# A change to a kernel

A Trainium2 kernel in raw Bass. Each change is traced through the code before it is run; then its result is given, and at the end why.

## The inputs

From the reference program:

~~~python
kernel_name = 'mk_decoder_postln_d1_seqx_r4_838ca9'
~~~

The reference program's inputs, by name, type and shape:

~~~text
x: float32 [2, 512, 1024]
ctx_4096: float32 [2, 1024, 1024]
L0_attn_in_proj_w: float32 [1024, 4096]
L0_attn_conv_w: float32 [2048, 4]
L0_attn_conv_b: float32 [2048]
L0_attn_x_proj_w: float32 [96, 2048]
L0_attn_dt_proj_w: float32 [2048, 64]
L0_attn_dt_bias: float32 [2048]
L0_attn_A_log: float32 [2048, 16]
L0_attn_D_param: float32 [2048]
L0_attn_out_proj_w: float32 [1024, 2048]
L0_attn_dt_ln_w: float32 [64]
L0_attn_B_ln_w: float32 [16]
L0_attn_C_ln_w: float32 [16]
L0_xattn_Wq: float32 [1536, 1024]
L0_xattn_Wk: float32 [384, 1024]
L0_xattn_Wv: float32 [384, 1024]
L0_xattn_Wo: float32 [1024, 1536]
L0_ffn_w1: float32 [3584, 1024]
L0_ffn_w1_scale: float32 [28, 8]
L0_ffn_w3: float32 [3584, 1024]
L0_ffn_w3_scale: float32 [28, 8]
L0_ffn_w2: float32 [1024, 3584]
L0_ffn_w2_scale: float32 [8, 28]
~~~

## The kernel

This version passes the check below. Parts that the changes do not touch are left out, as marked.

~~~python
from contextlib import ExitStack
import numpy as np
import concourse.bass as bass
from concourse import mybir
F32 = mybir.dt.float32
F32R = mybir.dt.float32r
ALU = mybir.AluOpType
ACT = mybir.ActivationFunctionType
AX_X = mybir.AxisListType.X
P = 128
B, L, H = 2, 512, 1024
TOK = B * L
HT = H // P
DIN, NS, R, KC = 2048, 16, 64, 4
IT = DIN // P
E = R + 2 * NS
ZN = IT - 2
CTX = 1024
NH, KV, HD = 16, 4, 96
G = NH // KV
S = CTX + L
ST = S // P
QT = L // P
# ... lines 24 to 30 left out
class Phase:
    def __init__(self, nc):
        self.nc, self.banks, self.sems = nc, ExitStack(), []
    def bank(self, name, shape):
        return self.banks.enter_context(self.nc.psum_tensor(name, shape, F32))
    def sem(self, name):
        self.sems.append(self.nc.alloc_semaphore(name))
        return self.sems[-1]
# ... lines 39 to 44 left out
    def __init__(self, nc, phase, at=BASE):
        self.nc, self.phase, self.at = nc, phase, at
# ... lines 47 to 55 left out
def f32(ap):
    return ap.bitcast(F32)
def three_passes(nc, out, w_hi, w_lo, x_hi, x_lo, start, stop):
    nc.tensor.matmul(out, w_hi, x_hi, start=start, stop=False)
    nc.tensor.matmul(out, w_hi, x_lo, start=False, stop=False)
    return nc.tensor.matmul(out, w_lo, x_hi, start=False, stop=stop)
def mamba_in(nc, res, d):
    sb = Arena(nc, "in")
    def sem(n):
        return res.sem("in_" + n)
# ... lines 66 to 96 left out
    ps = [res.bank(f"in_ps{s}", [P, B, L]) for s in range(2)]
    ps_dt = [res.bank(f"in_ps_dt{s}", [P, B, L]) for s in range(2)]
    ps_xp, ps_ms = ps_dt[0][0:E], ps_dt[1][0:E]
    ps_x, ps_t = [ps_dt[0], ps_dt[1], ps[0]], ps[1]
# ... lines 101 to 354 left out
def mamba_scan(nc, res, d):
    sb = Arena(nc, "scan")
    def sem(n):
        return res.sem("scan_" + n)
    NIT = B * IT
    CG = 4
    CW = P // CG
    NB = NS // CG
    NK = NS // 2
    NP = NK * NIT
    SL, SG, SA = 4, 4, 3
# ... lines 366 to 368 left out
    TOKS = 256
    NCH = B * CTX // TOKS
    BPC = NSUM // NCH
# ... lines 372 to 391 left out
    kb = [sb(f"kb{s}", [P, TOKS]) for s in range(2)]
# ... lines 393 to 430 left out
    with nc.Block() as block:
        @block.sync
        def _(sp):
# ... lines 434 to 444 left out
            def store(it):
                sp.wait_ge(epi_done, it + 1)
                sp.dma_start(d["y"][it], yb[it % 2][:]).then_inc(y_st[it % 2], 16)
# ... lines 448 to 498 left out
        def _(act):
            def diagonal(it):
                nc.scalar.activation(d_diag[it % 2][:], ident[:], ACT.Copy, scale=d_p[:, it % IT:it % IT + 1]).then_inc(diag_done, 1)
            def store_keys(q):
                c, i = divmod(q, KF)
                b, at = divmod(c * TOKS, CTX)
# ... lines 505 to 533 left out
            for n in range(NP):
# ... lines 535 to 550 left out
                at = ps_a[n % SA]
                for h in range(2):
                    c = 2 * (k % 2) + h
                    e = 2 * k + h
                    nc.scalar.activation(at[:, h * L + h:(h + 1) * L], dt[it % 2][:, c, h:L], ACT.Exp,
                                         scale=a_neg[:, it % IT, e:e + 1]).then_inc(a_ready, 1)
# ... lines 557 to 581 left out
        def _(pool):
# ... lines 583 to 589 left out
            for n in range(NP):
# ... lines 591 to 598 left out
                nc.gpsimd.tensor_tensor(dbx[n % SL][:].rearrange("p (h l) -> p h l", h=2), u[it % 2][:, c:c + 2],
                                        b_bc[:, b, k // 2].unsqueeze(1).to_broadcast([P, 2, L]),
                                        ALU.mult).then_inc(dbx_ready, 1)
# ... lines 602 to 604 left out
        def _(pe):
# ... lines 606 to 636 left out
            for t in range(NSUM):
# ... lines 638 to 649 left out
                for c in range(CG):
                    h = c % 2
                    nc.tensor.matmul(ps_y[c * CW:(c + 1) * CW], sel[:], g[(2 * t + c // 2) % SG][:, h * L:(h + 1) * L],
                                     start=False, stop=m == NB - 1).then_inc(summed, 1)
                c, at = divmod(t, BPC)
# ... lines 655 to 661 left out
class Norm:
    def __init__(self, nc, res, phase, v, mean_w, eps, sq, std, rstd, ps_mean, ps_var, summed=False, shared=0, like=None):
        def sem(n):
            return res.sem(f"{phase}_ln_{n}")
# ... lines 666 to 704 left out
    def center_tile(self, dve, m):
        dve.wait_ge(self.mean_done, 1)
        self.nc.vector.tensor_tensor(self.tile(m), self.tile(m), self.ps_mean, ALU.subtract).then_inc(self.c_done, 1)
# ... lines 708 to 738 left out
    def scale(self, dve):
        dve.wait_ge(self.std_done, 1)
        self.nc.vector.reciprocal(self.rstd[:], self.std[:]).then_inc(self.rstd_done, 1)
# ... lines 742 to 744 left out
        for m in range(self.by_vector):
            self.nc.vector.tensor_tensor(self.tile(m), self.tile(m), self.rstd[:], ALU.mult).then_inc(self.out_done, 1)
    def pool(self, pool):
        pool.wait_ge(self.rstd_done, 1)
        pool.wait_ge(self.c_done, HT)
        for m in range(self.by_vector, HT):
            self.nc.gpsimd.tensor_tensor(self.tile(m), self.tile(m), self.rstd[:], ALU.mult).then_inc(self.out_pool, 1)
    def wait_tile(self, eng, m):
        if m < self.by_vector:
            eng.wait_ge(self.out_done, m + 1)
        else:
            eng.wait_ge(self.out_pool, m - self.by_vector + 1)
# ... lines 757 to 762 left out
def project_norm_qkv(nc, res, d):
    sb = Arena(nc, "mid")
    def sem(n):
        return res.sem("mid_" + n)
# ... lines 767 to 776 left out
    kb = [sb(f"kb{s}", [P, L]) for s in range(2)]
    vb = [sb(f"vb{s}", [P, KW]) for s in range(2)]
    qb = [sb(f"qb{s}", [P, B, L]) for s in range(2)]
# ... lines 780 to 800 left out
    ps = res.bank("mid_ps", [P, 8, L])
# ... lines 802 to 811 left out
    v_ld, h_ld = sem("v_ld"), sem("h_ld")
# ... lines 813 to 820 left out
    kv_hi_done, kv_lo_done = sem("kv_hi_done"), sem("kv_lo_done")
# ... lines 822 to 826 left out
    def steps(eng, body, between):
        for i, (first, last) in enumerate(((0, 3), (3, 5), (5, KT // 2 - 1))):
# ... lines 829 to 838 left out
        with eng.Fori(KT // 2 + 3, NSTEP // 2) as j:
            for s in range(2):
                body(2 * j + s, s)
# ... lines 842 to 846 left out
    with nc.Block() as block:
        @block.sync
        def _(sp):
# ... lines 850 to 866 left out
            for m in range(HT):
                if m % 4 == 0:
                    next_steps(5 + m // 4, 6 + m // 4)
                sp.dma_start(v[:, m], d["x_t"][m]).then_inc(v_ld, 16)
# ... lines 871 to 876 left out
            sp.wait_ge(kv_lo_done, 2)
            for s in range(2):
                sp.dma_start(wq[s][:], d["w_q"][s]).then_inc(wq_ld[s], 16)
            def store_q(m, s):
                sp.wait_ge(qb_done, m + 3)
                sp.dma_start(q_out[m], qb[s][:]).then_inc(q_st[s], 16)
# ... lines 883 to 896 left out
        def _(act):
            def step(n, s):
# ... lines 899 to 902 left out
                nc.scalar.activation(w_hi[s][:], w[s][:], ACT.Copy).then_inc(hi_done, 1)
                act.wait_ge(gated, n + 1)
                nc.scalar.activation(a_hi[s][:], a[s][:], ACT.Copy).then_inc(hi_done, 1)
            def split_w(b):
                act.wait_ge(wraw_ld[b], 16)
                nc.scalar.activation((wk_hi, wv_hi)[b][:], wraw[b][:], ACT.Copy).then_inc(kv_hi_done, 1)
            def split(q):
# ... lines 910 to 915 left out
                nc.scalar.activation(h_hi[q % 2][:], src, ACT.Copy).then_inc(h_hi_done, 1)
            def place(q):
                return (q // CC, q % CC * L) if q < B * CC else (q - B * CC, CTX)
            def keys(q):
                b, t0 = place(q)
                for i in range(KF):
# ... lines 922 to 925 left out
                    nc.scalar.activation(kb[n % 2][:], ps_k[:, n % 2], ACT.Copy).then_inc(kb_done, 1)
                    act.wait_ge(kb_done, n + 3)
                    act.dma_start(d["k"][b, i * P:(i + 1) * P, t0:t0 + L], kb[n % 2][:]).then_inc(k_st[n % 2], 16)
            def values(q):
                b, t0 = place(q)
                for i in range(VT):
                    if q == 2 and i in (1, 3):
                        ln[i // 2].root(act)
                    n = VT * q + i
                    act.wait_ge(v_mm, n + 1)
                    if n >= 2:
                        act.wait_ge(v_st[n % 2], 16 * (n // 2))
                    nc.scalar.activation(vb[n % 2][:], ps_v[:, n % 2, 0:KW], ACT.Copy).then_inc(vb_done, 1)
                    act.wait_ge(vb_done, n + 3)
                    act.dma_start(d["v"][b, :, :, t0 // P + i].rearrange("g p d -> p g d"),
                                  vb[n % 2][:].rearrange("p (g d) -> p g d", g=KV)).then_inc(v_st[n % 2], 16)
                    if q == 1:
                        half = HT // 2 * (i % 2)
                        ln[i // 2].squares(act, range(half, half + HT // 2))
            def split_wq(m, s):
                act.wait_ge(wq_ld[s], 16 * (m // 2) + 16)
                nc.scalar.activation(wq_hi[s][:], wq[s][:], ACT.Copy).then_inc(wq_hi_done, 1)
            def query(m, s):
                act.wait_ge(q_mm, m + 1)
                act.wait_ge(q_st[s], 16 * (m // 2))
                nc.scalar.activation(qb[s][:], ps_q[:, s], ACT.Copy).then_inc(qb_done, 1)
            for free in (kb_done, vb_done, qb_done):
                act.sem_inc(free, 2)
# ... lines 954 to 957 left out
            for q in range(NCH):
                if q >= B * CC:
                    keys(q)
                values(q)
# ... lines 962 to 972 left out
        def _(dve):
            def step(n, s):
                dve.wait_ge(hi_done, 2 * n + 1)
                nc.vector.tensor_tensor(w_lo[s][:], w[s][:], f32(w_hi[s][:]), ALU.subtract).then_inc(lo_done, 1)
                dve.wait_ge(hi_done, 2 * n + 2)
                nc.vector.tensor_tensor(a_lo[s][:], a[s][:], f32(a_hi[s][:]), ALU.subtract).then_inc(lo_done, 1)
            def split_w(b):
                dve.wait_ge(kv_hi_done, b + 1)
                nc.vector.tensor_tensor((wk_lo, wv_lo)[b][:], wraw[b][:], f32((wk_hi, wv_hi)[b][:]),
                                        ALU.subtract).then_inc(kv_lo_done, 1)
            def split(q):
                dve.wait_ge(h_hi_done, q + 1)
                src = h[:] if q < B * CC else latent(q)
                nc.vector.tensor_tensor(h_lo[q % 2][:], src, f32(h_hi[q % 2][:]), ALU.subtract).then_inc(h_lo_done, 1)
            def add(b):
                dve.wait_ge(used, KT * (b + 1) + 1)
                dve.wait_ge(v_ld, 16 * HT)
                for m in (range(HT), (2, 3, 0, 1, *range(4, HT)))[b]:
                    c = v[:, m, b * L:(b + 1) * L]
                    nc.vector.tensor_tensor(c, c, ps[:, m], ALU.add).then_inc(v_done, 1)
            def set_norm(b):
                if b == 0:
                    dve.wait_ge(kv_lo_done, 2)
# ... lines 996 to 1011 left out
            for b in range(B):
                ln[b].scale(dve)
                split(B * CC + b)
            with dve.Fori(0, QF // 2) as j:
                for s in range(2):
                    dve.wait_ge(wq_hi_done, 2 * j + s + 1)
                    nc.vector.tensor_tensor(wq_lo[s][:], wq[s][:], f32(wq_hi[s][:]), ALU.subtract).then_inc(wq_lo_done, 1)
        @block.gpsimd
        def _(pool):
            with pool.Fori(0, NSTEP // 2) as j:
                for s in range(2):
                    pool.wait_ge(silu_done, 2 * j + s + 1)
                    nc.gpsimd.tensor_tensor(a[s][:], a[s][:], gate[s][:], ALU.mult).then_inc(gated, 1)
        @block.tensor
        def _(pe):
            def step(n, s, start=False, stop=False):
                pe.wait_ge(lo_done, 2 * n + 2)
                for m in range(HT):
                    if start and n > 0:
                        pe.wait_ge(v_done, m + 1)
                    c = slice(m * P, (m + 1) * P)
                    last = three_passes(nc, ps[:, m], w_hi[s][:, c], w_lo[s][:, c], a_hi[s][:], a_lo[s][:], start, stop)
                last.then_inc(used, 1)
            def keys(q):
                s = q % 2
                pe.wait_ge(h_lo_done, q + 1)
                for i in range(KF):
                    n = KF * (q - B * CC) + i
                    pe.wait_ge(kb_done, n + 1)
                    c = slice(i * P, (i + 1) * P)
                    for k in range(HT):
                        last = three_passes(nc, ps_k[:, n % 2], wk_hi[:, k, c], wk_lo[:, k, c],
                                            h_hi[s][:, k], h_lo[s][:, k], k == 0, k == HT - 1)
                    last.then_inc(k_mm, 1)
            def values(q, part):
                s = q % 2
                pe.wait_ge(h_lo_done, q + 1)
                for i in part:
                    pe.wait_ge(vb_done, VT * q + i + 1)
                    c = slice(i * P, (i + 1) * P)
                    for k in range(HT):
                        last = three_passes(nc, ps_v[:, i % 2, 0:KW], h_hi[s][:, k, c], h_lo[s][:, k, c],
                                            wv_hi[:, k], wv_lo[:, k], k == 0, k == HT - 1)
                    last.then_inc(v_mm, 1)
            pe.sem_inc(used, 1)
# ... lines 1057 to 1065 left out
            pe.wait_ge(kv_lo_done, 2)
            values(0, range(VT))
            pe.wait_ge(v_done, B * HT)
            values(1, range(1))
            for b in range(B):
                ln[b].mean(pe)
            values(1, range(1, VT))
            values(2, [0])
            ln[0].variance(pe)
            values(2, [1, 2, 3])
            ln[1].variance(pe)
            for q in range(3, NCH):
                if q >= B * CC:
                    keys(q)
                values(q, range(VT))
            for b in range(B):
                pe.wait_ge(ln[b].std_done, 1)
            with pe.Fori(0, QF // 2) as j:
                for s in range(2):
                    pe.wait_ge(wq_lo_done, 2 * j + s + 1)
                    pe.wait_ge(qb_done, 2 * j + s + 1)
                    for b in range(B):
                        for k in range(HT):
                            last = three_passes(nc, ps_q[:, s, b], wq_hi[s][:, k], wq_lo[s][:, k],
                                                h_hi[b][:, k], h_lo[b][:, k], k == 0, k == HT - 1)
                    last.then_inc(q_mm, 1)
def attention(nc, res, d):
    sb = Arena(nc, "at")
    def sem(n):
        return res.sem("at_" + n)
    NHD = B * NH
    NW = B * KV
    SCALE = 1.0 / float(HD) ** 0.5
    NSL = 6
    NQ = 4
    LAG = 4
    NB1 = P - HD
# ... lines 1103 to 1114 stand in the diff
    neg_max = sb("neg_max", [P, QT, HD + 1], F32R)
    ident = sb("ident", [P, P])
    ident_r = sb("ident_r", [P, P], F32R)
# ... lines 1118 to 1347 stand in the diff
    NLB = 2 * HT
    sb = Arena(nc, "ff")
    def sem(n):
        return res.sem("ff_" + n)
    attn_at = Arena(nc, "ff_attn", sb.at)
    a_hi, a_lo = zip(*((attn_at(f"a_hi{b}", [P, KT, L], F32R), attn_at(f"a_lo{b}", [P, KT, L], F32R)) for b in range(B)))
    x_hi, x_lo = zip(*((sb(f"x_hi{b}", [P, HT, L], F32R), sb(f"x_lo{b}", [P, HT, L], F32R)) for b in range(B)))
    assert HT <= KT
    h_hi, h_lo = sb("h_hi", [P, CF, B, L], F32R), sb("h_lo", [P, CF, B, L], F32R)
    assert attn_at.at <= sb.at
    y = sb("y", [P, HT, TOK])
    wo_at = Arena(nc, "ff_wo", sb.at)
    wo = [wo_at(f"wo{s}", [P, KH, P]) for s in range(2)]
    wo_hi = [wo_at(f"wo_hi{s}", [P, KH, P], F32R) for s in range(2)]
    wo_lo = [wo_at(f"wo_lo{s}", [P, KH, P], F32R) for s in range(2)]
    w, w_hi, w_lo = [None] * 4, [None] * 4, [None] * 4
    for s in (1, 3, 0, 2):
        if s == 0:
            raw1 = Arena(nc, "ff_raw1", sb.at)("a_raw", [P, KT, L])
        w[s] = sb(f"w{s}", [P, HT, P])
        w_hi[s], w_lo[s] = sb(f"w_hi{s}", [P, HT, P], F32R), sb(f"w_lo{s}", [P, HT, P], F32R)
        assert s != 3 or wo_at.at <= sb.at
    raw_at = sb.at
    w2 = [sb(f"w2_{s}", [P, CF, P]) for s in range(2)]
    w2_hi = [sb(f"w2_hi{s}", [P, CF, P], F32R) for s in range(2)]
    w2_lo = [sb(f"w2_lo{s}", [P, CF, P], F32R) for s in range(2)]
    sg = sb("sg", [P, B, L])
    hf = sb("hf", [P, B, L])
    ps_y = [res.bank(f"ff_ps_y{s}", [P, B, L])[:] for s in range(2)]
    std, rstd = sb("std", [P, B, L]), sb("rstd", [P, B, L])
    raw0 = Arena(nc, "ff_raw0", raw_at)("a_raw", [P, KT, L])
    assert raw_at + 4 * KT * L <= sb.at and KT * L <= 2 * 3 * HT * P
    a_raw = (raw0, raw1)
    scales = [sb(f"scale{n}", [P, FT * HT]) for n in range(3)]
    mean_w, eps = sb("mean_w", [P, P]), sb("eps", [P, 2])
    def norm(name, b, mean_bank, var_bank, **how):
        one = slice(b, b + 1)
        return Norm(nc, res, name, y[:, :, b * L:(b + 1) * L], mean_w, eps, [sg[:, one], hf[:, one]], std[:, one],
                    rstd[:, one], mean_bank, var_bank, **how)
    ps_o = [ps_y[s][:, 0] for s in range(2)]
# ... lines 1388 to 1390 left out
    ps_g, ps_u = res.bank("ff_ps_g", [P, B, L]), res.bank("ff_ps_u", [P, B, L])
    a_ld = [[sem(f"a_ld{b}_{i}") for i in range(KT // 2)] for b in range(B)]
    wo_ld = [sem(f"wo_ld{s}") for s in range(2)]
    v_ld = [sem(f"v_ld{i}") for i in range(2)]
# ... lines 1395 to 1400 left out
    x_hi_done, x_lo_done = ([sem(f"x_{part}_done{b}") for b in range(B)] for part in ("hi", "lo"))
# ... lines 1402 to 1406 left out
    with nc.Block() as block:
        @block.sync
        def _(sp):
# ... lines 1410 to 1412 left out
            def load_a(b, pair):
                c = slice(2 * pair, 2 * pair + 2)
                sp.dma_start(a_raw[b][:, c], attn[c, :, b].rearrange("i p l -> p i l")).then_inc(a_ld[b][pair], 16)
            def load_v(i):
                c = slice(HT // 2 * i, HT // 2 * (i + 1))
                sp.dma_start(y[:, c], d["x1"][c].rearrange("m p t -> p m t")).then_inc(v_ld[i], 16)
# ... lines 1419 to 1465 left out
        def _(act):
            def split_w(f, e):
                for i in range(2):
# ... lines 1469 to 1471 left out
                    nc.scalar.activation(w_hi[2 * i + e][:], w[2 * i + e][:], ACT.Copy).then_inc(w_hi_done, 1)
            def split_w2(n, s):
                act.wait_ge(w2s_done, n + 1)
                act.wait_ge(y_mm, n)
                nc.scalar.activation(w2_hi[s][:], w2[s][:], ACT.Copy).then_inc(w2_hi_done, 1)
            def split_wo(n, s):
                act.wait_ge(wo_ld[s], 16 * (n // 2 + 1))
                nc.scalar.activation(wo_hi[s][:], wo[s][:], ACT.Copy).then_inc(wo_hi_done, 1)
            def split_x(b):
                for m in range(HT):
                    ln_x[b].wait_tile(act, m)
                    nc.scalar.activation(x_hi[b][:, m], y[:, m, b * L:(b + 1) * L], ACT.Copy).then_inc(x_hi_done[b], 1)
            def split_a(b, pair):
                c = slice(2 * pair, 2 * pair + 2)
                act.wait_ge(a_ld[b][pair], 16)
                nc.scalar.activation(a_hi[b][:, c], a_raw[b][:, c], ACT.Copy).then_inc(a_hi_done, 1)
# ... lines 1488 to 1506 left out
            for i in range(2):
                act.wait_ge(ws_done, i + 1)
                nc.scalar.activation(w_hi[2 * i][:], w[2 * i][:], ACT.Copy).then_inc(w_hi_done, 1)
# ... lines 1510 to 1513 left out
            def chunk(c, last=False):
                for f in range(CF):
# ... lines 1516 to 1526 left out
                    nc.scalar.activation(h_hi[:, f], hf[:], ACT.Copy).then_inc(h_hi_done, 1)
# ... lines 1528 to 1541 left out
        def _(dve):
            def scale_w(f, e):
                for i in range(2):
# ... lines 1545 to 1547 left out
                    nc.vector.tensor_tensor(w[slot][:], w[slot][:], sc, ALU.mult).then_inc(ws_done, 1)
            def rest_w(f, e):
                for i in range(2):
                    slot = 2 * i + e
                    dve.wait_ge(w_hi_done, 2 * f + i + 1)
                    nc.vector.tensor_tensor(w_lo[slot][:], w[slot][:], f32(w_hi[slot][:]),
                                            ALU.subtract).then_inc(w_lo_done, 1)
            def scale_w2(n, s):
                dve.wait_ge(w2_ld[s], 16 * (n // 2 + 1))
                sc = scales[2][:, bass.ds(n * CF, CF)].unsqueeze(2).to_broadcast([P, CF, P])
                nc.vector.tensor_tensor(w2[s][:], w2[s][:], sc, ALU.mult).then_inc(w2s_done, 1)
            def rest_w2(n, s):
                dve.wait_ge(w2_hi_done, n + 1)
                nc.vector.tensor_tensor(w2_lo[s][:], w2[s][:], f32(w2_hi[s][:]), ALU.subtract).then_inc(w2_lo_done, 1)
# ... lines 1562 to 1565 left out
            def split_wo(n, s):
                dve.wait_ge(wo_hi_done, n + 1)
                nc.vector.tensor_tensor(wo_lo[s][:], wo[s][:], f32(wo_hi[s][:]), ALU.subtract).then_inc(wo_lo_done, 1)
            def add_o(b, m, s):
                dve.wait_ge(wo_used, NLB * b + 2 * m + 2)
                c = ln_x[b].tile(m)
                nc.vector.tensor_tensor(c, c, ps_o[s].unsqueeze(1), ALU.add).then_inc(v_done, 1)
                dve.wait_ge(v_done, HT * b + m + 1)
                ln_x[b].add(dve, m)
            def split_x(b):
                for m in range(HT):
                    dve.wait_ge(x_hi_done[b], m + 1)
                    nc.vector.tensor_tensor(x_lo[b][:, m], y[:, m, b * L:(b + 1) * L], f32(x_hi[b][:, m]),
                                            ALU.subtract).then_inc(x_lo_done[b], 1)
            def split_a(b, pair):
                c = slice(2 * pair, 2 * pair + 2)
                dve.wait_ge(a_hi_done, KT // 2 * b + pair + 1)
                nc.vector.tensor_tensor(a_lo[b][:, c], a_raw[b][:, c], f32(a_hi[b][:, c]), ALU.subtract).then_inc(a_lo_done, 1)
            ln_x[0].constants()
            dve.sem_inc(y_done, 1)
# ... lines 1586 to 1592 left out
            for i, (first, last) in enumerate(((0, 2), (2, 3), (3, 4))):
                if i < 2:
                    dve.wait_ge(v_ld[i], 16)
# ... lines 1596 to 1620 left out
            def chunk(c, last=False):
                for f in range(CF):
# ... lines 1623 to 1633 left out
                    nc.vector.tensor_tensor(hf[:], sg[:], ps_u[:], ALU.mult).then_inc(hf_done, 1)
                    dve.wait_ge(h_hi_done, ff + 1)
                    nc.vector.tensor_tensor(h_lo[:, f], hf[:], f32(h_hi[:, f]), ALU.subtract).then_inc(h_lo_done, 1)
# ... lines 1637 to 1671 left out
        def _(pe):
# ... lines 1673 to 1697 left out
            for free in (g_mm, u_mm, y_mm):
                pe.sem_inc(free, 1)
# ... lines 1700 to 1742 left out
def decoder_layer(nc, d):
# ... lines 1744 to 1747 left out
    attn = d["attn"][1:].rearrange("(b h) e l -> b (h e) l", b=B).rearrange("b (i p) l -> i p b l", p=P)
    def phase(f, *args):
        res = Phase(nc)
# ... lines 1751 to 1804 left out
~~~

## The check

Each version is built for the chip and then run in the instruction-level simulator with its race detector on. The run must end, and the outputs must be finite and agree with the reference within bounds. A version can fail by a data race, a semaphore race, a deadlock, NaN or inf, wrong values, a read of memory that it has not written, or a refusal by the build. The simulator fills memory that was never written with NaN and refuses most reads of bytes that still belong to an earlier tile. The race detector takes semaphore waits and drains, with what follows from them, as order. Queue order serves between TensorE's matmuls and transposes, except in the row-tile case below; on another engine it does not order a compute instruction's write after an earlier compute instruction's read, whatever the distance. It also counts as data races, when nothing orders them, two engines on one PSUM bank and 32-partition quadrant, reads included; two matmuls from different row tiles of one tiling mode into one bank and quadrant; and two Pool instructions in which different Q7 cores both read or both write the same 16 partitions, the cores being counted from each operand's start partition. A wait on an engine's compute instruction covers its earlier compute instructions. Most reads of SBUF or PSUM bytes last written under another tensor's name are refused, padding included.

## Change 1, to the kernel above

~~~diff
--- before.py
+++ after.py
@@ -1103,12 +1103,12 @@
     k = sb("k", [HD, S])
     v = sb("v", [P, ST, HD])
     q = [sb(f"q{s}", [HD, L]) for s in range(2)]
-    k_hi = [sb(f"k_hi{s}", [HD + 1, S], F32R) for s in range(2)]
-    k_lo = [sb(f"k_lo{s}", [HD, S], F32R) for s in range(2)]
+    ka, kb, kc = ([sb(f"k{n}{s}", [P, S], F32R) for s in range(2)] for n in "abc")
+    qa, qb, qc = ([sb(f"q{n}{s}", [P, L], F32R) for s in range(NQ)] for n in "abc")
+    k_lo = sb("k_lo", [HD, S], F32R)
+    q_lo = [sb(f"q_lo{s}", [HD, L], F32R) for s in range(2)]
     v_hi = [sb(f"v_hi{s}", [P, ST, P], F32R) for s in range(2)]
     v_lo = [sb(f"v_lo{s}", [P, ST, P], F32R) for s in range(2)]
-    q_hi = [sb(f"q_hi{s}", [HD + 1, L], F32R) for s in range(NQ)]
-    q_lo = [sb(f"q_lo{s}", [HD, L], F32R) for s in range(NQ)]
     p = [sb(f"p{s}", [P, L]) for s in range(NSL)]
     p_hi = [sb(f"p_hi{s}", [P, L], F32R) for s in range(NSL)]
     p_lo = [sb(f"p_lo{s}", [P, L], F32R) for s in range(NSL)]
@@ -1118,230 +1118,294 @@
     rs = sb("rs", [P, L])
     on = [sb(f"on{s}", [HD, L]) for s in range(2)]
     NB = S // L
-    ps_mx = res.bank("at_ps_mx", [P, NB, L])
-    ps_s = [res.bank(f"at_ps_s{s}", [P, L]) for s in range(2)]
-    ps_o = [res.bank(f"at_ps_o{s}", [P, L]) for s in range(2)]
-    ps_t = res.bank("at_ps_t", [HD + 1, L])
+    ps = res.bank("at_ps", [P, 8, L])
+    ps_mx, ps_first = ps[:, 0:NB], ps[:, NB:2 * NB]
+    ps_s = [ps[:, NB + s] for s in range(2)]
+    ps_o = [ps[:, NB + 2 + s] for s in range(2)]
+    ps_t = ps[0:HD + 1, NB + 4]
     q_ld = [sem(f"q_ld{s}") for s in range(2)]
     on_st = [sem(f"on_st{s}") for s in range(2)]
-    id_ld, id_done, kv_ld = sem("id_ld"), sem("id_done"), sem("kv_ld")
-    set_done, pool_set, before_done = sem("set_done"), sem("pool_set"), sem("before_done")
-    kv_hi_done, kv_lo_done = sem("kv_hi_done"), sem("kv_lo_done")
+    id_ld, id_done, k_ld, v_ld = sem("id_ld"), sem("id_done"), sem("k_ld"), sem("v_ld")
+    k_stacked = [sem(f"k_stacked{s}") for s in range(2)]
+    q_stacked = [sem(f"q_stacked{s}") for s in range(2)]
+    set_done, pool_set = sem("set_done"), sem("pool_set")
+    k_hi_done, k_lo_done, v_hi_done, v_lo_done = sem("k_hi_done"), sem("k_lo_done"), sem("v_hi_done"), sem("v_lo_done")
     q_hi_done, q_lo_done = sem("q_hi_done"), sem("q_lo_done")
-    mx_mm, max_done, t_mm, row_done = sem("mx_mm"), sem("max_done"), sem("t_mm"), sem("row_done")
+    mx_mm, max_done, col_done, t_mm = sem("mx_mm"), sem("max_done"), sem("col_done"), sem("t_mm")
+    row_done, row_copied = sem("row_done"), sem("row_copied")
     s_mm, p_hi_done, pv_mm = sem("s_mm"), sem("p_hi_done"), sem("pv_mm")
-    exp_done = sem("exp_done")
-    p_lo_done = sem("p_lo_done")
+    exp_done, p_lo_done = sem("exp_done"), sem("p_lo_done")
     rs_done, on_done = sem("rs_done"), sem("on_done")
-    def heads(eng, body):
-        for w in range(NW):
-            for g in range(G):
-                body(G * w + g, w, g, w % 2)
-    SET, POOL_SET = 5, 2 + 2 * LAG
-    SPLIT_AT = ((1, 4), (1, 7), (1, 10), (2, 1), (2, 4), (2, 9))
+    SET, POOL_SET = 7, 2
+    STACKS = 5
+    SPLIT_AT = ((1, 2), (1, 3), (1, 4), (2, 0), (2, 1), (2, 3))
     with nc.Block() as block:
         @block.sync
         def _(sp):
             def load_kv(w):
-                sp.dma_start(k[:], d["k"].rearrange("b (g e) s -> (b g) e s", g=KV)[w]).then_inc(kv_ld, 16)
-                sp.dma_start(v[:], d["v"].rearrange("b g p t d -> (b g) p t d")[w]).then_inc(kv_ld, 16)
-            def load_q(hd, s):
-                sp.dma_start(q[s][:], d["q"].rearrange("b (h e) l -> (b h) e l", h=NH)[hd % NHD]).then_inc(q_ld[s], 16)
-            def store(hd, s):
+                sp.dma_start(k[:], d["k"].rearrange("b (g e) s -> (b g) e s", g=KV)[w]).then_inc(k_ld, 16)
+                sp.dma_start(v[:], d["v"].rearrange("b g p t d -> (b g) p t d")[w]).then_inc(v_ld, 16)
+            def load_q(hd):
+                sp.dma_start(q[hd % 2][:], d["q"].rearrange("b (h e) l -> (b h) e l", h=NH)[hd]).then_inc(q_ld[hd % 2], 16)
+            def stack_q(hd):
+                s, e = hd % 2, hd % NQ
+                sp.wait_ge(q_hi_done, hd + 1)
+                sp.dma_start(f32(qb[e][0:64]), f32(qa[e][32:96])).then_inc(q_stacked[s], 16)
+                sp.dma_start(f32(qa[e][96:128]), f32(qa[e][0:32])).then_inc(q_stacked[s], 16)
+                sp.wait_ge(q_lo_done, hd + 1)
+                sp.dma_start(f32(qb[e][64:128]), f32(q_lo[s][0:64])).then_inc(q_stacked[s], 16)
+                sp.dma_start(f32(qc[e][0:32]), f32(q_lo[s][64:96])).then_inc(q_stacked[s], 16)
+                sp.dma_start(f32(qc[e][64:96]), f32(q_lo[s][64:96])).then_inc(q_stacked[s], 16)
+            def stack_k(w):
+                s = w % 2
+                sp.wait_ge(k_hi_done, 3 * w + 3)
+                sp.dma_start(f32(kb[s][64:128]), f32(ka[s][0:64])).then_inc(k_stacked[s], 16)
+                sp.dma_start(f32(kc[s][0:32]), f32(ka[s][64:96])).then_inc(k_stacked[s], 16)
+                sp.dma_start(f32(kc[s][64:96]), f32(ka[s][64:96])).then_inc(k_stacked[s], 16)
+                sp.wait_ge(k_lo_done, w + 1)
+                sp.dma_start(f32(ka[s][96:128]), f32(k_lo[0:32])).then_inc(k_stacked[s], 16)
+                sp.dma_start(f32(kb[s][0:64]), f32(k_lo[32:96])).then_inc(k_stacked[s], 16)
+            def store(hd):
                 sp.wait_ge(on_done, 3 * hd + 3)
-                sp.dma_start(d["attn"][hd], on[s][:]).then_inc(on_st[s], 16)
-            def body(hd, w, g, s):
-                if g == 0:
-                    sp.wait_ge(kv_lo_done, 2 * w + 2)
-                    load_kv((w + 1) % NW)
-                sp.wait_ge(q_lo_done, hd + 2)
-                load_q(hd + 3, 1 - g % 2)
-                store(hd, g % 2)
-            load_q(0, 0)
+                sp.dma_start(d["attn"][hd + 1], on[hd % 2][:]).then_inc(on_st[hd % 2], 16)
             load_kv(0)
-            load_q(1, 1)
+            load_q(0)
+            load_q(1)
             sp.dma_start(ident[:], d["ident"]).then_inc(id_ld, 16)
-            sp.wait_ge(q_lo_done, 1)
-            load_q(2, 0)
-            heads(sp, body)
-            store(NHD, 0)
-            sp.wait_ge(on_st[0], 16 * (NHD // 2 + 1))
-            sp.wait_ge(on_st[1], 16 * (NHD // 2))
-            sp.wait_ge(q_ld[0], 16 * (NHD // 2 + 2))
-            sp.wait_ge(q_ld[1], 16 * (NHD // 2 + 1))
-            sp.wait_ge(kv_ld, 32 * (NW + 1))
+            sp.wait_ge(set_done, SET)
+            stack_q(0)
+            stack_k(0)
+            load_q(2)
+            stack_q(1)
+            for hd in range(NHD):
+                w, g = divmod(hd, G)
+                if g == 0 and w + 1 < NW:
+                    sp.wait_ge(v_lo_done, w + 1)
+                    load_kv(w + 1)
+                if hd + 3 < NHD:
+                    sp.wait_ge(q_lo_done, hd + 2)
+                    load_q(hd + 3)
+                if hd:
+                    store(hd - 1)
+                if hd + 2 < NHD:
+                    stack_q(hd + 2)
+                if g == 1 and w + 1 < NW:
+                    stack_k(w + 1)
+            store(NHD - 1)
+            for s in range(2):
+                sp.wait_ge(on_st[s], 16 * NHD // 2)
         @block.scalar
         def _(act):
-            def split_kv(w, s, part):
-                act.wait_ge(kv_ld, 32 * (w + 1))
+            def split_kv(w, part):
+                s = w % 2
                 if part < 3:
                     c = slice(part * L, (part + 1) * L)
-                    nc.scalar.activation(k_hi[s][0:HD, c], k[:, c], ACT.Copy).then_inc(kv_hi_done, 1)
+                    act.wait_ge(k_ld, 16 * (w + 1))
+                    nc.scalar.activation(ka[s][0:HD, c], k[:, c], ACT.Copy).then_inc(k_hi_done, 1)
                 else:
                     c = slice((part - 3) * ST // 3, (part - 2) * ST // 3)
-                    nc.scalar.activation(v_hi[s][:, c, 0:HD], v[:, c], ACT.Copy).then_inc(kv_hi_done, 1)
-            def queries(hd, s):
-                act.wait_ge(q_ld[s % 2], 16 * (hd // 2 + 1))
-                nc.scalar.activation(q_hi[s][0:HD], q[s % 2][:], ACT.Copy).then_inc(q_hi_done, 1)
-            def row(hd, s):
+                    act.wait_ge(v_ld, 16 * (w + 1))
+                    nc.scalar.activation(v_hi[s][:, c, 0:HD], v[:, c], ACT.Copy).then_inc(v_hi_done, 1)
+            def queries(hd):
+                act.wait_ge(q_ld[hd % 2], 16 * (hd // 2 + 1))
+                nc.scalar.activation(qa[hd % NQ][0:HD], q[hd % 2][:], ACT.Copy).then_inc(q_hi_done, 1)
+            def row(hd):
                 act.wait_ge(t_mm, hd + 1)
-                nc.scalar.activation(q_hi[s][HD:HD + 1], ps_t[HD:HD + 1], ACT.Copy).then_inc(row_done, 1)
-            def body(hd, w, g, s):
-                for t in range(ST):
-                    n = ST * hd + t
-                    act.wait_ge(s_mm, n + 1)
-                    act.wait_ge(p_lo_done, n + 1)
-                    nc.scalar.activation(p[t % NSL][:], ps_s[t % 2][:], ACT.Exp, scale=SCALE).then_inc(exp_done, 1)
-                    act.wait_ge(exp_done, n + 3)
-                    act.wait_ge(pv_mm, n + 1)
-                    nc.scalar.activation(p_hi[t % NSL][:], p[t % NSL][:], ACT.Copy).then_inc(p_hi_done, 1)
-                    if t == 6:
-                        queries(hd + 2, (g + 2) % NQ)
-                    if (g, t) in SPLIT_AT:
-                        if SPLIT_AT.index((g, t)) == 0:
-                            act.wait_ge(pv_mm, NSL + ST * G * w)
-                        split_kv(w + 1, 1 - s, SPLIT_AT.index((g, t)))
-                    if t == 10:
-                        row(hd + 1, (g + 1) % NQ)
-            act.sem_inc(exp_done, 2)
-            queries(0, 0)
-            for part in range(6):
-                split_kv(0, 0, part)
-            queries(1, 1)
+                nc.scalar.activation(qc[hd % NQ][HD:HD + 1], ps_t[HD:HD + 1], ACT.Copy).then_inc(row_done, 1)
+            def exponential(hd, t):
+                n = ST * hd + t
+                act.wait_ge(s_mm, n + 1)
+                if n >= NSL:
+                    act.wait_ge(p_lo_done, n - NSL + 1)
+                nc.scalar.activation(p[t % NSL][:], ps_s[t % 2], ACT.Exp, scale=SCALE).then_inc(exp_done, 1)
+            def head(hd, t):
+                n = ST * hd + t
+                act.wait_ge(exp_done, n + 1)
+                if n >= NSL:
+                    act.wait_ge(pv_mm, n - NSL + 1)
+                nc.scalar.activation(p_hi[t % NSL][:], p[t % NSL][:], ACT.Copy).then_inc(p_hi_done, 1)
+            for part in range(3):
+                split_kv(0, part)
+            queries(0)
+            for part in range(3, 6):
+                act.wait_ge(pool_set, POOL_SET)
+                split_kv(0, part)
             act.wait_ge(id_ld, 16)
             nc.scalar.activation(ident_r[:], ident[:], ACT.Copy).then_inc(id_done, 1)
-            row(0, 0)
-            act.wait_ge(before_done, 1)
-            heads(act, body)
+            queries(1)
+            row(0)
+            for hd in range(NHD):
+                w, g = divmod(hd, G)
+                for j in range(ST // 2):
+                    exponential(hd, 2 * j)
+                    exponential(hd, 2 * j + 1)
+                    if j == 5 and hd + 1 < NHD:
+                        row(hd + 1)
+                    head(hd, 2 * j)
+                    head(hd, 2 * j + 1)
+                    if j == 1 and hd + 2 < NHD:
+                        queries(hd + 2)
+                    if (g, j) in SPLIT_AT and w + 1 < NW:
+                        split_kv(w + 1, SPLIT_AT.index((g, j)))
         @block.vector
         def _(dve):
-            def split_k(w, s):
-                dve.wait_ge(kv_hi_done, 6 * w + 3)
-                nc.vector.tensor_tensor(k_lo[s][:], k[:], f32(k_hi[s][0:HD]), ALU.subtract).then_inc(kv_lo_done, 1)
-            def split_v(w, s):
-                dve.wait_ge(kv_hi_done, 6 * w + 6)
-                nc.vector.tensor_tensor(v_lo[s][:, :, 0:HD], v[:], f32(v_hi[s][:, :, 0:HD]),
-                                        ALU.subtract).then_inc(kv_lo_done, 1)
-            def queries(hd, s):
+            def split_k(w):
+                dve.wait_ge(k_hi_done, 3 * w + 3)
+                if w:
+                    dve.wait_ge(k_stacked[1 - w % 2], 16 * STACKS * ((w - 1) // 2 + 1))
+                nc.vector.tensor_tensor(k_lo[:], k[:], f32(ka[w % 2][0:HD]), ALU.subtract).then_inc(k_lo_done, 1)
+            def split_v(w):
+                dve.wait_ge(v_hi_done, 3 * w + 3)
+                nc.vector.tensor_tensor(v_lo[w % 2][:, :, 0:HD], v[:], f32(v_hi[w % 2][:, :, 0:HD]),
+                                        ALU.subtract).then_inc(v_lo_done, 1)
+            def queries(hd):
                 dve.wait_ge(q_hi_done, hd + 1)
-                nc.vector.tensor_tensor(q_lo[s][:], q[s % 2][:], f32(q_hi[s][0:HD]), ALU.subtract).then_inc(q_lo_done, 1)
-            def maximum(hd, i):
+                if hd >= 2:
+                    dve.wait_ge(q_stacked[hd % 2], 16 * STACKS * (hd // 2))
+                nc.vector.tensor_tensor(q_lo[hd % 2][:], q[hd % 2][:], f32(qa[hd % NQ][0:HD]), ALU.subtract).then_inc(q_lo_done, 1)
+            def maximum(hd, i, at=ps_mx):
                 dve.wait_ge(mx_mm, QT * hd + i + 1)
-                dve.wait_ge(t_mm, hd)
-                nc.vector.tensor_reduce(neg_max[:, i, HD:HD + 1], ps_mx[:].rearrange("p n l -> p (n l)"), AX_X,
+                if hd:
+                    dve.wait_ge(t_mm, hd)
+                nc.vector.tensor_reduce(neg_max[:, i, HD:HD + 1], at.rearrange("p n l -> p (n l)"), AX_X,
                                         ALU.max, negate=True).then_inc(max_done, 1)
-            def reciprocals(hd, e):
-                dve.wait_ge(pv_mm, NSL + ST * hd)
+            def row(hd):
+                dve.wait_ge(t_mm, hd + 1)
+                nc.vector.tensor_copy(qc[hd % NQ][NB1:NB1 + 1], ps_t[NB1:NB1 + 1]).then_inc(row_copied, 1)
+            def second_column(hd):
+                dve.wait_ge(max_done, QT * (hd + 1))
+                if hd:
+                    dve.wait_ge(t_mm, hd)
+                nc.vector.tensor_copy(neg_max[:, :, NB1:NB1 + 1], neg_max[:, :, HD:HD + 1]).then_inc(col_done, 1)
+            def reciprocals(hd):
+                dve.wait_ge(pv_mm, ST * (hd + 1))
                 dve.wait_ge(on_done, 3 * hd)
-                nc.vector.reciprocal(rs[HD:P], ps_o[1 - e][HD:P]).then_inc(rs_done, 1)
-            def divide(hd, e):
+                nc.vector.reciprocal(rs[HD:P], ps_o[hd % 2][HD:P]).then_inc(rs_done, 1)
+            def divide(hd):
                 dve.wait_ge(rs_done, hd + 1)
-                dve.wait_ge(on_st[e], 16 * (hd // 2))
+                if hd >= 2:
+                    dve.wait_ge(on_st[hd % 2], 16 * (hd // 2))
                 for c in range(0, HD, NB1):
-                    nc.vector.tensor_tensor(on[e][c:c + NB1], ps_o[1 - e][c:c + NB1], rs[HD:P], ALU.mult).then_inc(on_done, 1)
-            def body(hd, w, g, s):
-                maximum(hd + 1, 0)
-                maximum(hd + 1, 1)
-                reciprocals(hd, g % 2)
-                maximum(hd + 1, 2)
-                divide(hd, g % 2)
-                maximum(hd + 1, 3)
-                queries(hd + 2, (g + 2) % NQ)
-                if g == 1:
-                    split_k(w + 1, 1 - s)
-                if g == 2:
-                    split_v(w + 1, 1 - s)
+                    nc.vector.tensor_tensor(on[hd % 2][c:c + NB1], ps_o[hd % 2][c:c + NB1], rs[HD:P], ALU.mult).then_inc(on_done, 1)
             nc.vector.memset(neg_max[:].bitcast(F32), 0.0).then_inc(set_done, 1)
             for s in range(2):
-                nc.vector.memset(k_hi[s][HD:HD + 1].bitcast(F32), 1.0).then_inc(set_done, 1)
+                nc.vector.memset(kc[s][NB1:NB1 + 1].bitcast(F32), 1.0).then_inc(set_done, 1)
+                nc.vector.memset(kc[s][HD:HD + 1].bitcast(F32), 1.0).then_inc(set_done, 1)
             nc.vector.memset(v_hi[0][:, :, HD:P].bitcast(F32), 1.0).then_inc(set_done, 1)
             nc.vector.memset(v_lo[0][:, :, HD:P].bitcast(F32), 0.0).then_inc(set_done, 1)
             dve.wait_ge(set_done, SET)
+            queries(0)
+            split_k(0)
             maximum(0, 0)
-            queries(0, 0)
-            maximum(0, 1)
-            split_k(0, 0)
+            maximum(0, 1, ps_first)
             maximum(0, 2)
-            split_v(0, 0)
-            maximum(0, 3)
-            queries(1, 1)
-            heads(dve, body)
-            reciprocals(NHD, 0)
-            divide(NHD, 0)
+            maximum(0, 3, ps_first)
+            second_column(0)
+            row(0)
+            split_v(0)
+            queries(1)
+            for hd in range(NHD):
+                w, g = divmod(hd, G)
+                more = hd + 1 < NHD
+                if more:
+                    maximum(hd + 1, 0)
+                    maximum(hd + 1, 1)
+                if hd:
+                    reciprocals(hd - 1)
+                if more:
+                    maximum(hd + 1, 2)
+                if hd:
+                    divide(hd - 1)
+                if more:
+                    maximum(hd + 1, 3)
+                    second_column(hd + 1)
+                if hd + 2 < NHD:
+                    queries(hd + 2)
+                if more:
+                    row(hd + 1)
+                if g == 1 and w + 1 < NW:
+                    split_k(w + 1)
+                if g == 2 and w + 1 < NW:
+                    split_v(w + 1)
+            reciprocals(NHD - 1)
+            divide(NHD - 1)
         @block.gpsimd
         def _(pool):
-            def body(hd, w, g, s):
-                for t in range(ST):
-                    n = ST * hd + t
-                    pool.wait_ge(p_hi_done, n + 1)
-                    pool.wait_ge(pv_mm, n + 1)
-                    nc.gpsimd.tensor_tensor(p_lo[t % NSL][:], p[t % NSL][:], f32(p_hi[t % NSL][:]),
-                                            ALU.subtract).then_inc(p_lo_done, 1)
-            for t in range(NSL - LAG, NSL):
-                nc.gpsimd.memset(p_hi[t][:].bitcast(F32), 1.0).then_inc(pool_set, 1)
-                nc.gpsimd.memset(p_lo[t][:].bitcast(F32), 0.0).then_inc(pool_set, 1)
-            nc.gpsimd.memset(v_hi[1][:].bitcast(F32), 1.0).then_inc(pool_set, 1)
-            nc.gpsimd.memset(v_lo[1][:].bitcast(F32), 0.0).then_inc(pool_set, 1)
-            pool.sem_inc(p_lo_done, NSL)
-            heads(pool, body)
+            nc.gpsimd.memset(v_hi[1][:, :, HD:P].bitcast(F32), 1.0).then_inc(pool_set, 1)
+            nc.gpsimd.memset(v_lo[1][:, :, HD:P].bitcast(F32), 0.0).then_inc(pool_set, 1)
+            for n in range(ST * NHD):
+                pool.wait_ge(p_hi_done, n + 1)
+                if n >= NSL:
+                    pool.wait_ge(pv_mm, n - NSL + 1)
+                nc.gpsimd.tensor_tensor(p_lo[n % NSL][:], p[n % NSL][:], f32(p_hi[n % NSL][:]),
+                                        ALU.subtract).then_inc(p_lo_done, 1)
         @block.tensor
         def _(pe):
-            def maximum(hd, w, e, s, i):
+            def maximum(hd, i, at=ps_mx, behind=0):
                 if i == 0:
                     pe.wait_ge(q_hi_done, hd + 1)
-                    pe.wait_ge(kv_hi_done, 6 * w + 3)
-                pe.wait_ge(max_done, QT * hd + i)
+                    pe.wait_ge(k_hi_done, 3 * (hd // G) + 3)
+                if QT * hd + i > behind:
+                    pe.wait_ge(max_done, QT * hd + i - behind)
                 for c in range(NB):
-                    last = nc.tensor.matmul(ps_mx[:, c], q_hi[e][0:HD, i * P:(i + 1) * P],
-                                            k_hi[s][0:HD, c * L:(c + 1) * L], start=True, stop=True)
+                    last = nc.tensor.matmul(at[:, c], qa[hd % NQ][0:HD, i * P:(i + 1) * P],
+                                            ka[hd // G % 2][0:HD, c * L:(c + 1) * L], start=True, stop=True)
                 last.then_inc(mx_mm, 1)
             def transposes(hd):
-                pe.wait_ge(max_done, QT * hd + QT)
-                pe.wait_ge(row_done, hd)
+                pe.wait_ge(col_done, hd + 1)
+                if hd:
+                    pe.wait_ge(row_done, hd)
+                    pe.wait_ge(row_copied, hd)
                 for i in range(QT):
-                    last = nc.tensor.matmul(ps_t[0:HD + 1, i * P:(i + 1) * P], neg_max[:, i], ident_r[:], start=True, stop=True)
+                    last = nc.tensor.matmul(ps_t[:, i * P:(i + 1) * P], neg_max[:, i], ident_r[:], start=True, stop=True)
                 last.then_inc(t_mm, 1)
-            def scores(hd, t, e, s):
-                pe.wait_ge(exp_done, ST * hd + t + 1)
-                c = slice(t * P, (t + 1) * P)
-                nc.tensor.matmul(ps_s[t % 2][:], k_hi[s][:, c], q_hi[e][:], start=True, stop=False)
-                nc.tensor.matmul(ps_s[t % 2][:], k_hi[s][0:HD, c], q_lo[e][:], start=False, stop=False)
-                nc.tensor.matmul(ps_s[t % 2][:], k_lo[s][:, c], q_hi[e][0:HD], start=False, stop=True).then_inc(s_mm, 1)
-            def values(bank, t, s):
-                three_passes(nc, ps_o[bank][:], v_hi[s][:, t], v_lo[s][:, t], p_hi[t % NSL][:], p_lo[t % NSL][:],
+            def scores(hd, j):
+                s, e = hd // G % 2, hd % NQ
+                for t in (2 * j, 2 * j + 1):
+                    n = ST * hd + t
+                    if n >= 2:
+                        pe.wait_ge(exp_done, n - 1)
+                    c = slice(t * P, (t + 1) * P)
+                    nc.tensor.matmul(ps_s[t % 2], ka[s][:, c], qa[e][:], start=True, stop=False)
+                    nc.tensor.matmul(ps_s[t % 2], kb[s][:, c], qb[e][:], start=False, stop=False)
+                if j == 0:
+                    pe.wait_ge(row_done, hd + 1)
+                    pe.wait_ge(row_copied, hd + 1)
+                for t in (2 * j, 2 * j + 1):
+                    c, r = slice(t * P, (t + 1) * P), slice(64 * (t % 2), 64 * (t % 2) + NB1 + 1)
+                    nc.tensor.matmul(ps_s[t % 2], kc[s][r, c], qc[e][r], start=False, stop=True).then_inc(s_mm, 1)
+            def values(n):
+                hd, t = divmod(n, ST)
+                pe.wait_ge(p_lo_done, n + 1)
+                if t == 0:
+                    pe.wait_ge(v_lo_done, hd // G + 1)
+                    if hd >= 2:
+                        pe.wait_ge(on_done, 3 * (hd - 1))
+                s = hd // G % 2
+                three_passes(nc, ps_o[hd % 2], v_hi[s][:, t], v_lo[s][:, t], p_hi[t % NSL][:], p_lo[t % NSL][:],
                              t == 0, t == ST - 1).then_inc(pv_mm, 1)
-            def body(hd, w, g, s):
-                e = g % 2
-                pe.wait_ge(row_done, hd + 1)
-                pe.wait_ge(q_lo_done, hd + 1)
-                if g == 0:
-                    pe.wait_ge(kv_lo_done, 2 * w + 2)
-                for t in range(ST):
-                    scores(hd, t, g, s)
-                    pe.wait_ge(p_lo_done, NSL + ST * hd + t - LAG + 1)
-                    if t < LAG:
-                        values(1 - e, ST + t - LAG, s if g else 1 - s)
-                    else:
-                        if t == LAG:
-                            pe.wait_ge(on_done, 3 * hd)
-                        values(e, t - LAG, s)
-                    if t in (0, 2, 5, 7):
-                        nw = w + 1 if g == G - 1 else w
-                        maximum(hd + 1, nw, (g + 1) % NQ, 1 - s if g == G - 1 else s, (0, 2, 5, 7).index(t))
-                    if t == 10:
-                        transposes(hd + 1)
             for i in range(QT):
-                maximum(0, 0, 0, 0, i)
+                maximum(0, i, ps_first if i % 2 else ps_mx, 1)
             pe.wait_ge(id_done, 1)
             pe.wait_ge(set_done, SET)
             pe.wait_ge(pool_set, POOL_SET)
-            nc.tensor.matmul(ps_o[1][:], v_hi[1][:, 0], p_hi[NSL - 1][:], start=True, stop=False).then_inc(before_done, 1)
-            pe.sem_inc(pv_mm, NSL - LAG)
             transposes(0)
-            heads(pe, body)
-            for t in range(ST - LAG, ST):
-                pe.wait_ge(p_lo_done, NSL + ST * (NHD - 1) + t + 1)
-                values(1, t, 1)
+            for hd in range(NHD):
+                w, g = divmod(hd, G)
+                pe.wait_ge(q_stacked[hd % 2], 16 * STACKS * (hd // 2 + 1))
+                if g == 0:
+                    pe.wait_ge(k_stacked[w % 2], 16 * STACKS * (w // 2 + 1))
+                for j in range(ST // 2):
+                    scores(hd, j)
+                    if j == 5 and hd + 1 < NHD:
+                        transposes(hd + 1)
+                    for n in range(ST * hd + 2 * j - LAG, ST * hd + 2 * j - LAG + 2):
+                        if n >= 0:
+                            values(n)
+                    if j < QT and hd + 1 < NHD:
+                        maximum(hd + 1, j)
+            for n in range(ST * NHD - LAG, ST * NHD):
+                values(n)
 def attention_out_feed_forward(nc, res, d, attn, out):
     KT = NH * HD // P
     KH = KT // 2
~~~

### Trace

1. Hunks in order.
 - Buffers: `k_hi`/`q_hi` are replaced by stacked `ka,kb,kc` (2 slots) and `qa,qb,qc` (4 slots). `k_lo` becomes single and `q_lo` has 2 slots.
 - PSUM: one `ps` of 8 banks. `ps_mx` is 0-2, `ps_first` 3-5, `ps_s` 3 and 4, `ps_o` 5 and 6, `ps_t` 7.
 - Semaphores: `kv_*` are split into k and v. `k_stacked`, `q_stacked`, `col_done` and `row_copied` are new. `before_done` and the dummy pre-increments are gone.
 - SP: SBUF-to-SBUF stacking copies and `attn[hd + 1]`.
 - ACT, DVE, Pool and PE: loops re-indexed without dummy heads; scores become two K=128 passes and one K=33 pass.

2. Do the three passes make the right sum? `ka` holds k_hi[0:96] and k_lo[0:32]; `qa` holds q_hi[0:96] and q_hi[0:32]. `kb` holds k_lo[32:96] and k_hi[0:64]; `qb` holds q_hi[32:96] and q_lo[0:64]. `kc` rows 0:32 and 64:96 hold k_hi[64:96], against q_lo[64:96]. Rows 32 and 96 hold ones against the negative maximum. That gives hi·hi, lo·hi and hi·lo, each once.

3. Is every byte read also written? The K=33 pass uses `r` = 0:33 or 64:97. Rows 33:64 and 97:128 of `kc`/`qc` are never read. `ka`, `kb`, `qa`, `qb` are filled in all 128 rows. `v_hi[1]` is memset only in 96:128, and the split fills 0:96 before `v_lo_done`. Old `p_hi` start values have no reader now. `neg_max` is memset whole, so its 97 columns are defined.

4. Set counts: DVE makes 1+4+2 = 7 = SET, Pool makes 2 = POOL_SET. Both waits can be met.

5. Does `ps_first` clash with scores? PE: i=1 has no wait and writes banks 3-5. i=2 waits max_done 1, i=3 waits max_done 2, so each bank set is read before it is rewritten. `transposes(0)` waits col_done 1, after max_done 4, so scores into bank 3 follow all DVE reads. Bank 5 values come later still.

6. Can ACT and DVE reading `ps_t` together collide? ACT reads partition 96, DVE reads partition 32. The Trainium skill's PSUM page states that different quadrants of one bank may be accessed together. The next transposes wait `row_done` and `row_copied`, which closes the write side. neg_max column 32 is copied from column 96 after max_done 4(hd+1), and the next writes wait t_mm.

7. K=33 matmuls start at partition 0 for even t, 64 for odd t, so they lie in two row tiles. Even t always goes to bank 3, odd t to bank 4, so no bank is shared by the pair. The K=128 passes before them are another tiling mode in the same bank; queue order must serve there. The skill's TensorE page says matmuls complete in program order, so the `s_mm` increments come in order. Reuse of bank 3 waits exp_done n-1: at n=2, exp 0 is done.

8. q slots. ACT writes `qa[(hd+2)%4]` at head hd, j=1, after s_mm 12hd+4. Head hd-2 is therefore finished on PE, its stacking copies included. `load_q(hd+3)` waits q_lo_done hd+2, which means query hd+1, of the same raw slot, is consumed. `q_lo[hd%2]` is rewritten after q_stacked ≥ 80·(hd//2): for hd=2, 80, all five copies of head 0.

9. Can copies of head hd fill the count meant for head hd-2? `stack_q(2)` may issue two copies on `q_stacked[0]` while DVE waits for 80 there. They issue only after q_hi_done 3, which ACT makes after s_mm 4, and PE passed q_stacked 80 before that. So 80 stands before any new increment, and the DVE wait, itself behind q_hi_done 3, is already satisfied. No mixed fill exists. The same holds for hd=3 with slot 1.

10. k slots. For w+1, ACT splits at head 4w+1, j=2,3,4, after s_mm of that head; PE has left window w-1. `kb`, `kc` and the `ka` tail are written after k_hi_done 3(w+1)+3, so they inherit that order. `k_lo` is rewritten after `k_stacked[1 - w % 2]`: w=1 needs slot 0 ≥ 80; w=3 needs 160. Raw k is reloaded after v_lo_done w+1, which on DVE comes after split_k(w), and v_hi_done covers the ACT reads.

11. v slots. ACT part 3 at head 4w+2, j=0 follows head n=12(4w+2)+1, which waited pv_mm 48w+20. The last use by window w-1 is 48w. Closed.

12. p slots: n=6 exp waits p_lo_done 1; `p_hi` waits pv_mm 1; Pool waits pv_mm 1. Since `p_lo_done` follows `p_hi_done`, ACT's own earlier read of `p` is covered as well.

13. Does the start deadlock? SP waits q_hi 1, q_lo 1, k_hi 3, k_lo 1, all issued by ACT and DVE before they need PE. DVE `queries(1)` sits behind `row(0)` (t_mm 1), which needs only ident, sets and col_done. ACT `queries(1)` precedes `row(0)`. `stack_q(1)` then completes; head 0 needs only `stack_q(0)` and `stack_k(0)`.

14. Middle head: PE issues maxima at j=0..3. DVE's reciprocals(hd-1) needs pv_mm 12hd, reached at PE j=1. Max 2, divide, max 3 and column copy follow before PE j=5. ACT `row(hd+1)` stands before head(10), while PE transposes at j=5 come before values(6,7) and need exp only up to 10. DVE `queries(hd+2)` needs ACT j=1. split_k needs ACT (1,4), split_v needs (2,3): both reachable. No cycle.

15. Output: values of head hd start at PE j=2 and, for hd≥2, wait on_done 3(hd-1). `rs` waits on_done 3hd. `attn[hd+1]` matches `d["attn"][1:]`. Last: PE drains n=380..383, pv_mm reaches 384, DVE finishes head 31. SP waits 16·32//2 = 256 on each store semaphore, 16 stores each.

16. Operands: partition starts are 0, 32, 64, 96 on engines; the 33-row span at 64 fits. Copies use `f32(...)` on both sides, so HWDGE does not cast. Space: about 156.7 KB in bytes per partition, well below 208 KiB unless BASE is large; Arena lines are left out.

17. Weighing: no fault found. Riskiest are the K=33 row-tile pass, closed by parity of t choosing both tile and bank, and the shared `q_stacked` count, closed by s_mm before q_hi_done. What remains is a builder check on float32r bytes arriving by DMA, or a stricter semaphore rule. The forecast is a pass.

Verdict before the run: it passes the check (chance of passing: 80 in 100).

### Result

The version passed the check. It also gave the right result on a Trainium2 chip.

## Why change 1 passed

A near version failed with a data race:

~~~text
PsumBankConflict: PSUM bank conflict (core 0): Activation READ(at_ps) and the earlier DVE READ(at_ps) both use PSUM bank 7, partitions 96-127, and nothing orders them: the earlier instruction is DVE instruction #832 and engine Activation is only synchronized with DVE instructions through #831.
Prior Instruction I-12727 : DVE TensorCopy wait:S[at_t_mm]>=1 out=[dt.float32r@at_qc0_9711_set+16384:[[512, 1], [1, 512]]] in=[dt.float32@at_ps_set+396800:[[4096, 1], [1, 512]]]  update:S[at_row_copied]++1
[cut]
~~~

From that version to this one:

~~~diff
--- before.py
+++ after.py
@@ -1132,5 +1132,5 @@
     k_hi_done, k_lo_done, v_hi_done, v_lo_done = sem("k_hi_done"), sem("k_lo_done"), sem("v_hi_done"), sem("v_lo_done")
     q_hi_done, q_lo_done = sem("q_hi_done"), sem("q_lo_done")
-    mx_mm, max_done, t_mm = sem("mx_mm"), sem("max_done"), sem("t_mm")
+    mx_mm, max_done, col_done, t_mm = sem("mx_mm"), sem("max_done"), sem("col_done"), sem("t_mm")
     row_done, row_copied = sem("row_done"), sem("row_copied")
     s_mm, p_hi_done, pv_mm = sem("s_mm"), sem("p_hi_done"), sem("pv_mm")
@@ -1272,5 +1272,10 @@
             def row(hd):
                 dve.wait_ge(t_mm, hd + 1)
-                nc.vector.tensor_copy(qc[hd % NQ][NB1:NB1 + 1], ps_t[HD:HD + 1]).then_inc(row_copied, 1)
+                nc.vector.tensor_copy(qc[hd % NQ][NB1:NB1 + 1], ps_t[NB1:NB1 + 1]).then_inc(row_copied, 1)
+            def second_column(hd):
+                dve.wait_ge(max_done, QT * (hd + 1))
+                if hd:
+                    dve.wait_ge(t_mm, hd)
+                nc.vector.tensor_copy(neg_max[:, :, NB1:NB1 + 1], neg_max[:, :, HD:HD + 1]).then_inc(col_done, 1)
             def reciprocals(hd):
                 dve.wait_ge(pv_mm, ST * (hd + 1))
@@ -1296,4 +1301,5 @@
             maximum(0, 2)
             maximum(0, 3, ps_first)
+            second_column(0)
             row(0)
             split_v(0)
@@ -1313,4 +1319,5 @@
                 if more:
                     maximum(hd + 1, 3)
+                    second_column(hd + 1)
                 if hd + 2 < NHD:
                     queries(hd + 2)
@@ -1346,5 +1353,5 @@
                 last.then_inc(mx_mm, 1)
             def transposes(hd):
-                pe.wait_ge(max_done, QT * hd + QT)
+                pe.wait_ge(col_done, hd + 1)
                 if hd:
                     pe.wait_ge(row_done, hd)
~~~

The riskiest place is PSUM bank 7 after each `t_mm`. ACT's `row` reads `ps_t[HD:HD + 1]` (partition 96) and DVE's `row` also reads `ps_t`, with nothing ordering the two.

In the near version DVE read `ps_t[HD:HD + 1]` too. The message's input offset 396800 is 96·4096 + 7·512, so partition 96, bank 7. The output offset 16384 is 32·512, row 32 of `qc0`. Both engines had only waited for `t_mm`, hence the unordered read pair in partitions 96-127.

This version reads `ps_t[NB1:NB1 + 1]`, partition 32, which is another quadrant. The rule comes from the check and the message, and the Trainium skill's PSUM page agrees. It reports read-against-read collisions on trn2 and clean runs on different quadrants of one bank.

Row 32 must then hold the same values. `second_column` copies column 96 of `neg_max` into column 32 after `max_done` reaches 4(hd+1), and `transposes` waits `col_done` hd+1. The next head's transposes wait `row_done` and `row_copied`, so PE's write does not meet either read.

The near version on a chip: not run.

The trace in hindsight. The forecast was right. Step 6 decided it: partition 96 for ACT, 32 for DVE, with the column copy and both row waits named. Step 7 rightly ties parity of t to both row tile and bank. Recounting 156,688 bytes, the 80 and 160 stack counts, pv_mm 48w+20 and the final 384 and 256 confirms them.
Step 13 is false in "head 0 needs only `stack_q(0)` and `stack_k(0)`": PE also waits `row_done` 1 and `row_copied` 1 at j=0, then `p_lo_done` and `v_lo_done` 1 for values. All can be met, so the conclusion stands.
Step 16's sum follows from the printed shapes, but its fit below 208 KiB rested on left-out Arena lines. The result settles that doubt, and those about float32r bytes arriving by DMA and the shared stack semaphores under the checker.

To carry over. When a change makes ACT and DVE both read one PSUM bank after the same wait, compute each read's 32-partition quadrant. If a read is moved to another quadrant, check that the same values are produced there and waited for before use.
